# A change to a kernel

A Trainium2 kernel in Tile. Each change is traced through the code before it is run; then its result is given, and at the end why.

## The inputs

From the reference program:

~~~python
kernel_name = 'mk_adaln_d2_jaxref_r8_197e6f'
~~~

The reference program's inputs, by name, type and shape:

~~~text
L0_attn_x: float32 [16, 256, 128]
L0_attn_Wqkv: float32 [128, 384]
L0_attn_bqkv: float32 [384]
L0_attn_Wout: float32 [128, 128]
L0_attn_bout: float32 [128]
L0_attn_rel_emb: float32 [511, 8]
L0_ffn_router_w: float32 [128, 16]
L0_ffn_router_b: float32 [16]
L0_ffn_gate_up_proj: float32 [16, 128, 256]
L0_ffn_gate_up_bias: float32 [16, 256]
L0_ffn_down_proj: float32 [16, 128, 128]
L0_ffn_down_bias: float32 [16, 128]
L0_c: float32 [16, 128]
L0_wmod: float32 [128, 768]
L1_attn_Wk: float32 [128, 1024]
L1_attn_Wv: float32 [128, 1024]
L1_attn_Wo: float32 [1024, 128]
L1_attn_gate: float32 [16, 2]
L1_attn_freqs: float32 [16, 64]
L1_ffn_W_r: float32 [128, 128]
L1_ffn_W_k: float32 [128, 128]
L1_ffn_W_v: float32 [128, 128]
L1_ffn_mu_r: float32 [128]
L1_ffn_mu_k: float32 [128]
L1_c: float32 [16, 128]
L1_wmod: float32 [128, 768]
~~~

## The kernel

This version passes the check below. Parts that the changes do not touch are left out, as marked.

~~~python
import math
import struct
from contextlib import ExitStack
import concourse.bass as bass
import concourse.tile as tile
from concourse import mybir
from concourse.bass import ts
from concourse.masks import make_identity
from concourse._compat import with_exitstack
F32 = mybir.dt.float32
AF = mybir.ActivationFunctionType
ALU = mybir.AluOpType
AX = mybir.AxisListType
ENG = mybir.EngineType
IN_ORDER = {ENG.PE, ENG.DVE, ENG.Activation, ENG.Pool}
P = 128
B, T, D = 16, 256, 128
NIT = T // P
NCH = B // 2
EPS = 1e-5
NH, DH = 16, 8
NU, NS = 2, 2
NR = NU * NS
ONES = 16
QSCALE = 1.0 / math.sqrt(DH)
ROUTED = (2, 7)
NE, TOPK = 16, 4
ALPHA, LIMIT = 1.702, 7.0
GONE = -3.0e38
HD = 1024
NJ = HD // P
PHASE = 10.0
ROUND = 12582912.0
TWO_PI = 2.0 * math.pi
TWO_PI_IN = 6.283185
PI_IN = 3.1415925
TWO_PI_HI = 6.28125
TWO_PI_LO = TWO_PI - TWO_PI_HI
@with_exitstack
def tile_adaln_two_layers(ctx: ExitStack, tc: tile.TileContext, a: dict, out: bass.AP):
    nc = tc.nc
    const = ctx.enter_context(tc.tile_pool(name="const", bufs=1))
    small = ctx.enter_context(tc.tile_pool(name="small", bufs=4))
    def load(name, shape, src):
        t = const.tile(shape, F32, tag=name, name=name)
        nc.sync.dma_start(t, src)
        return t
    ident = const.tile([P, P], F32, tag="ident", name="ident")
    make_identity(nc, ident)
    neg_half4 = const.tile([P, 4], F32, tag="neg_half4", name="neg_half4")
    nc.gpsimd.memset(neg_half4, -0.5)
    neg_half = neg_half4[:, 0:NIT]
    neg_one = const.tile([P, 4], F32, tag="neg_one", name="neg_one")
    nc.gpsimd.memset(neg_one, -1.0)
    half_pi = const.tile([P, 1], F32, tag="half_pi", name="half_pi")
    ramp = const.tile([P, NE], F32, tag="ramp", name="ramp")
    inv_sqrt_t = const.tile([P, NIT], F32, tag="inv_sqrt_t", name="inv_sqrt_t")
    def later_constants():
        nc.gpsimd.memset(half_pi, math.pi / 2)
        nc.gpsimd.iota(ramp, [[-1, NE]], base=NE, channel_multiplier=0, allow_small_or_imprecise_dtypes=True)
        nc.gpsimd.iota(inv_sqrt_t, [[P, NIT]], base=1, channel_multiplier=1, allow_small_or_imprecise_dtypes=True)
        nc.gpsimd.tensor_tensor(inv_sqrt_t, inv_sqrt_t, neg_half, ALU.pow)
    setup_pool = tc.tile_pool(name="setup", bufs=1, side="right")
    setup = setup_pool.__enter__()
    cT0 = setup.tile([P, B], F32, tag="cT0", name="cT0")
    nc.sync.dma_start(cT0, a["c0T"])
    wmod0 = setup.tile([P, 6 * D], F32, tag="wmod0", name="wmod0")
    nc.sync.dma_start(wmod0, a["wmod0"])
    x = []
    for b in range(B):
        t = const.tile([P, NIT, D], F32, tag=f"x{b}", name=f"x{b}")
        x.append(t)
    def load_x(b, queue=nc.sync):
        queue.dma_start(x[b], a["x"][b].rearrange("(i p) d -> p i d", p=P))
# ... lines 75 to 91 left out
    gates = const.tile([P, NJ, 2], F32, tag="gates", name="gates")
# ... lines 93 to 100 left out
    def gated(dst, src, pool, tag):
        shape = list(dst.shape)
        sign = pool.tile(shape, F32, tag=f"{tag}_sign", name=f"{tag}_sign")
        nc.vector.tensor_scalar(sign, src, 0.0, 2.0, ALU.is_ge, ALU.mult)
        size = pool.tile(shape, F32, tag=f"{tag}_size", name=f"{tag}_size")
        nc.vector.scalar_tensor_tensor(size, sign, 1.0, src, ALU.subtract, ALU.mult)
        nc.vector.tensor_scalar(size, size, 0.25, None, ALU.max)
        nc.vector.scalar_tensor_tensor(dst, sign, 1.0, size, ALU.subtract, ALU.mult)
    mod = [const.tile([P, 6, B], F32, tag=f"mod{n}", name=f"mod{n}") for n in range(2)]
    gbT0, gaT1, gbT1 = (const.tile([P, B], F32, tag=nm, name=nm) for nm in ("gbT0", "gaT1", "gbT1"))
    def silu(n, c, pool):
        half = pool.tile([P, B], F32, tag=f"silu_half{n}", name=f"silu_half{n}")
        nc.vector.tensor_scalar(half, c, 0.5, None, ALU.mult)
        sc = pool.tile([P, B], F32, tag=f"silu{n}", name=f"silu{n}")
        nc.scalar.activation(sc, c, AF.Tanh, scale=0.5)
        nc.vector.scalar_tensor_tensor(sc, sc, 1.0, half, ALU.add, ALU.mult)
        return sc
    def modulation(n, wmod, sc, ks, psum):
        pm = psum.tile([P, len(ks), B], F32, tag="m", name=f"pmod{n}_{ks[0]}")
        for i, k in enumerate(ks):
            nc.tensor.matmul(pm[:, i, :], wmod[:, ts(k, D)], sc, start=True, stop=True)
        nc.vector.tensor_copy(mod[n][:, ks[0] : ks[-1] + 1, :], pm)
        for k in (1, 4):
            if k in ks:
                nc.vector.tensor_scalar(mod[n][:, k, :], mod[n][:, k, :], 1.0, None, ALU.add)
    def figures(c, tag):
        stats = small.tile([P, 4, nc.vector.BN_STATS_DIM], F32, tag="stats", name=f"stats_{tag}_{c}")
        mv = small.tile([P, 4, nc.vector.BN_AGGR_DIM], F32, tag="mv", name=f"mv_{tag}_{c}")
        for i in range(4):
            nc.vector.bn_stats(stats[:, i, :], x[2 * c + i // 2][:, i % 2, :])
            nc.vector.bn_aggr(mv[:, i, :], stats[:, i, :])
        return mv
    def normalizer(c, mv, pool, tag):
        rstd = pool.tile([P, 4], F32, tag=f"rstd_{tag}", name=f"rstd_{tag}_{c}")
        nc.gpsimd.tensor_scalar(rstd, mv[:, :, 1], EPS, None, ALU.add)
        nc.gpsimd.tensor_tensor(rstd, rstd, neg_half4, ALU.pow)
        off = pool.tile([P, 4], F32, tag=f"mean_{tag}", name=f"mean_{tag}_{c}")
        nc.gpsimd.tensor_tensor(off, mv[:, :, 0], neg_one, ALU.mult)
        nc.gpsimd.tensor_tensor(off, off, rstd, ALU.mult)
        return rstd, off
    def normed(c, scale_off, pool, tag, place="hn3"):
        rstd, off = scale_off
        hn = pool.tile([P, 4, D], F32, tag=place, name=f"hn_{tag}_{c}")
        for i in range(4):
            nc.scalar.activation(
                hn[:, i, :],
                x[2 * c + i // 2][:, i % 2, :],
                AF.Identity,
                bias=off[:, i : i + 1],
                scale=rstd[:, i : i + 1],
            )
        return hn
    def turned(c, hn, psum, tag):
        pt = psum.tile([P, 4, P], F32, tag="m", name=f"pln_{tag}_{c}")
        for i in range(4):
            nc.tensor.transpose(pt[:, i, :], hn[:, i, :], ident)
        return pt
    def modulated(c, pt, shift, scale, dsts):
        for k in range(2):
            b = 2 * c + k
            nc.scalar.activation(
                dsts[k],
                pt[:, 2 * k : 2 * k + 2, :].rearrange("p i t -> p (i t)"),
                AF.Identity,
                bias=mod[1][:, shift, b : b + 1],
                scale=mod[1][:, scale, b : b + 1],
            )
    with ExitStack() as moe_scope:
        moe_in = moe_scope.enter_context(tc.tile_pool(name="moe_in", bufs=1))
        hT2 = [moe_in.tile([P, 2, T], F32, tag=f"hT2_{c}", name=f"hT2_{c}") for c in range(NCH)]
        def load_moe(name, shape, src):
            t = moe_in.tile(shape, F32, tag=name, name=name)
            nc.sync.dma_start(t, src)
            return t
        w_gu = load_moe("w_gu", [P, NE, 2 * D], a["gate_up"].rearrange("e h f -> h e f"))
        b_gu = load_moe("b_gu", [P, 2, NE], a["gate_up_b"])
        w_dn = load_moe("w_dn", [P, NE, D], a["down"].rearrange("e i h -> i e h"))
        b_dn = load_moe("b_dn", [NE, D], a["down_b"])
        logits = moe_in.tile([P, 4 * NCH, NE], F32, tag="logits", name="logits")
        scores_of = moe_in.tile([P, 4 * NCH, NE], F32, tag="scores", name="scores")
        score = [scores_of[:, 4 * c : 4 * c + 4, :] for c in range(NCH)]
        logit = [logits[:, 4 * c : 4 * c + 4, :] for c in range(NCH)]
        def route(c, rt):
            m = 4 * (c - ROUTED[ROUTED.index(c) - 1] if c != ROUTED[0] else c + 1)
            lg = logits[:, 4 * c + 4 - m : 4 * c + 4, :]
            shape = [P, m, NE]
            def tl(nm):
                return rt.tile([P, m, NE], F32, tag=f"rt_{nm}", name=f"rt_{nm}_{c}")
            def tl1(nm, k=0):
                return rt.tile([P, m], F32, tag=f"rt_{nm}", name=f"rt_{nm}_{c}_{k}")
            def wide(t):
                return t.unsqueeze(2).to_broadcast(shape)
            left, top = lg, None
            for k in range(TOPK):
                yield "late"
                most = tl1(f"most{min(k, 1)}", k)
                nc.vector.tensor_reduce(most, left, AX.X, ALU.max)
                top = top if k else most
                at = tl("at")
                nc.vector.tensor_tensor(at, left, wide(most), ALU.is_equal)
                nc.vector.tensor_tensor(at, at, ramp.unsqueeze(1).to_broadcast(shape), ALU.mult)
                yield "late"
                first = tl1("first", k)
                nc.vector.tensor_reduce(first, at, AX.X, ALU.max)
                nc.vector.tensor_tensor(at, at, wide(first), ALU.is_equal)
                yield "late"
                rest = tl("left")
                nc.vector.scalar_tensor_tensor(rest, at, GONE, left, ALU.mult, ALU.add)
                left = rest
            yield "late"
            chosen = tl("chosen")
            nc.vector.tensor_tensor(chosen, left, lg, ALU.not_equal)
            e = tl("exp")
            nc.vector.tensor_tensor(e, lg, wide(top), ALU.subtract)
            nc.scalar.activation(e, e, AF.Exp)
            nc.vector.tensor_tensor(e, e, chosen, ALU.mult)
            yield "late"
            total = tl1("total")
            nc.vector.tensor_reduce(total, e, AX.X, ALU.add)
            nc.vector.reciprocal(total, total)
            nc.vector.tensor_tensor(scores_of[:, 4 * c + 4 - m : 4 * c + 4, :], e, wide(total), ALU.mult)
        cross = moe_scope.enter_context(tc.tile_pool(name="cross", bufs=2))
        wide_pool = moe_scope.enter_context(tc.tile_pool(name="wide", bufs=3))
        dram = moe_scope.enter_context(tc.tile_pool(name="moe_dram", bufs=2, space=bass.MemoryType.DRAM))
        SOME = 4
        scTs, rows_, wide = {}, {}, {}
        def spread_scores(c, psum):
            psc = psum.tile([NE, 4, P], F32, tag="m", name=f"psc_{c}")
            for i in range(4):
                nc.tensor.transpose(psc[:, i, :], score[c][:, i, :], ident)
            scTs[c] = cross.tile([NE, 2 * T], F32, tag="scT", name=f"scT_{c}")
            nc.scalar.activation(scTs[c], psc.rearrange("e i t -> e (i t)"), AF.Copy, scale=1.0 / ALPHA)
            rows_[c] = dram.tile([NE, 2 * T], F32, tag="rows", name=f"scores_{c}")
            nc.sync.dma_start(rows_[c], scTs[c])
        def widened(q):
            c, h = divmod(q, NE // SOME)
            wide[q] = wide_pool.tile([P, SOME, 2 * T], F32, tag="wide", name=f"wide_{q}")
            nc.sync.dma_start(wide[q], rows_[c][h * SOME : (h + 1) * SOME, :].partition_broadcast(P))
        with ExitStack() as scope:
            ap = scope.enter_context(tc.tile_pool(name="attn", bufs=2))
            ap1 = scope.enter_context(tc.tile_pool(name="attn1", bufs=1))
            rt = scope.enter_context(tc.tile_pool(name="route", bufs=2))
            p_m = scope.enter_context(tc.tile_pool(name="pa_m", bufs=8, space=bass.MemoryType.PSUM))
            scope.enter_context(tc.manual_schedule(engines=IN_ORDER))
            home = {"psum": p_m}
            def bank(shape, nm):
                return home["psum"].tile(shape, F32, tag="m", name=nm)
            v_aug = [ap1.tile([P, 4, NH, 32], F32, tag=f"v_aug{i}", name=f"v_aug{i}") for i in range(2)]
            maxima = [ap1.tile([P, NIT, P], F32, tag=f"maxima{i}", name=f"maxima{i}") for i in range(3)]
            SOON = B - 4
            ga = {
                some: [
                    pool.tile([P, 4 if some else SOON, D], F32, tag=f"{nm}{some}", name=f"{nm}{some}", bufs=1)
# ... lines 254 to 257 left out
            def gate_row(b, i):
                some = SOON if b >= SOON else 0
                return ga[some][i][:, b - some : b - some + 1, :].to_broadcast([P, NIT, D])
            def filled(i):
                nc.gpsimd.memset(v_aug[i], 0.0)
                nc.gpsimd.memset(v_aug[i][:, :, :, DH : DH + 1], 1.0)
            sc0 = silu(0, cT0, setup)
            def rest_of_setup():
# ... lines 266 to 268 left out
                rows = setup.tile([B, D], F32, tag="rows", name="rows")
                gated(rows, pg, setup, "rows")
                there = dram.tile([B, D], F32, tag="ga_rows", name="ga_rows", bufs=1)
# ... lines 272 to 276 left out
                bias = ap1.tile([P, D], F32, tag="bias", name="bias")
# ... lines 278 to 307 left out
            def row_maxima(n, s):
                mx = maxima[n % 3]
                for g in range(4):
                    nc.vector.tensor_reduce(mx[:, :, 32 * g + ONES], s[g], AX.X, ALU.max, negate=True)
                return mx
            def with_maxima(n, mx):
                b, r = rounds[n]
                c, k = divmod(b, 2)
                pm = bank([P, NIT, P], f"pmx_{n}")
                for i in range(NIT):
                    nc.tensor.transpose(pm[:, i, :], mx[:, i, :], ident)
                q2 = ap.tile([P, T], F32, tag="q2", name=f"q2_{n}")
                nc.vector.tensor_tensor(q2, qs[c][:, r, k, :], pm.rearrange("p i t -> p (i t)"), ALU.add)
                return q2
            def weights(n, q2):
                b, r = rounds[n]
                c, k = divmod(b, 2)
                e = ap.tile([P, 4, NIT, T], F32, tag="exp", name=f"exp_{n}")
# ... lines 326 to 339 left out
            def values(n, e):
# ... lines 341 to 355 left out
                if r == 0:
                    outs[b] = cross.tile([P, NU, T], F32, tag="o", name=f"o_{b}")
# ... lines 358 to 360 left out
                else:
                    upper = ap.tile([P, T], F32, tag="upper", name=f"upper_{n}")
                    nc.scalar.copy(upper, po)
                    nc.gpsimd.tensor_tensor(o, o, upper, ALU.add)
            def normalized(c, tag):
                stats = small.tile([P, 4, nc.vector.BN_STATS_DIM], F32, tag="stats", name=f"stats_{tag}_{c}")
                mv = small.tile([P, 4, nc.vector.BN_AGGR_DIM], F32, tag="mv", name=f"mv_{tag}_{c}")
                rstd = small.tile([P, 4], F32, tag="rstd", name=f"rstd_{tag}_{c}")
                hn = cross.tile([P, 4, D], F32, tag="hn4", name=f"hn_{tag}_{c}")
# ... lines 370 to 400 left out
            def project(c):
# ... lines 402 to 411 left out
                hT = ap.tile([P, 2, T], F32, tag="hT", name=f"hT_{c}")
                h2 = hT.rearrange("p k t -> p (k t)")
                scaled(c, hn, 0, 1, hT, "a0")
                qx = ap.tile([P, NR, 2, T], F32, tag="qx", name=f"qx_{c}")
                kx = ap.tile([P, NU, 2, T], F32, tag="kx", name=f"kx_{c}")
# ... lines 417 to 443 left out
            def attn_end(b):
# ... lines 445 to 452 left out
                inv = small.tile([P, NIT, NH], F32, tag="inv", name=f"inv_{b}")
                nc.vector.reciprocal(inv, heads_[:, :, :, DH])
                on = cross.tile([P, NIT, NH, DH], F32, tag="heads", name=f"heads_{b}")
# ... lines 456 to 462 left out
                oT = cross.tile([P, NIT, P], F32, tag="oT", name=f"oT_{b}")
# ... lines 464 to 470 left out
                y = cross.tile([P, NIT, D], F32, tag="y", name=f"y_{b}")
# ... lines 472 to 474 left out
            def routed(c):
                pl = bank([P, 4, NE], f"pl_{c}")
                h2 = hT2[c].rearrange("p k t -> p (k t)")
                for i in range(4):
                    nc.tensor.matmul(pl[:, i, :], h2[:, ts(i, P)], wr, start=True, stop=True)
                return pl
            def with_bias(c, pl):
                nc.vector.tensor_tensor(logit[c], pl, br_bc.unsqueeze(1).to_broadcast([P, 4, NE]), ALU.add)
# ... lines 483 to 496 left out
            def start(steps, rank=1):
                tasks.append([next(steps), steps, rank])
                tasks.sort(key=lambda t: t[2])
            def take_step(place, all_of_them=False):
                for t in list(tasks):
                    if t[0] == place:
                        t[0] = next(t[1], None)
                        if t[0] is None:
                            tasks.remove(t)
                        if not all_of_them:
                            return
            start(project(0), rank=0)
            take_step("dve")
# ... lines 510 to 515 left out
            def first_scores(c):
                yield "mid"
                spread_scores(c, p_m)
                if c == 0:
                    widened(0)
                    widened(1)
            q2s, es = {}, {}
            for n in range(len(rounds) + 2):
                if n < len(rounds):
# ... lines 525 to 530 left out
                    mx = row_maxima(n, s)
                else:
                    take_step("dve")
                if 1 <= n <= len(rounds):
                    es[n - 1] = weights(n - 1, q2s.pop(n - 1))
                if n >= 3 and rounds[n - 3][1] == NR - 1:
                    b = rounds[n - 3][0]
                    start(chunk_end(b // 2) if b % 2 else attn_end(b))
                if n >= 2:
                    values(n - 2, es.pop(n - 2))
                take_step("mid")
                take_step("end")
# ... lines 543 to 545 left out
                take_step("after", True)
                take_step("late")
            take_step("take", True)
        setup_pool.__exit__(None, None, None)
        late = ctx.enter_context(tc.tile_pool(name="late", bufs=1, side="right"))
        lp = ctx.enter_context(tc.tile_pool(name="norm1", bufs=2, side="right"))
        fp = ctx.enter_context(tc.tile_pool(name="figures1", bufs=NCH, side="right"))
        def load_late(name, shape, src):
            t = late.tile(shape, F32, tag=name, name=name)
            nc.sync.dma_start(t, src)
            return t
        w_k1 = load_late("w_k1", [P, HD], a["Wk"])
        w_v1 = load_late("w_v1", [P, HD], a["Wv"])
        w_assoc = load_late("w_assoc", [P, NJ, D], a["Wo"].rearrange("(j p) f -> p j f", p=P))
        with ExitStack() as scope:
            mp = scope.enter_context(tc.tile_pool(name="moe", bufs=2))
            mp3 = scope.enter_context(tc.tile_pool(name="moe3", bufs=3))
            behind = scope.enter_context(tc.tile_pool(name="behind", bufs=2))
            p_g, p_u, p_acc, p_m = (
                scope.enter_context(tc.tile_pool(name=nm, bufs=n, space=bass.MemoryType.PSUM))
                for nm, n in (("pe_g", 3), ("pe_u", 2), ("pe_acc", 2), ("pe_m", 1))
            )
            scope.enter_context(tc.manual_schedule(engines=IN_ORDER))
            N = 2 * T
            accs, work = {}, {}
            def gate_up(n):
                c, e = divmod(n, NE)
                h2 = hT2[c].rearrange("p k t -> p (k t)")
                pg = p_g.tile([P, N], F32, tag="g", name=f"pg_{n}")
                nc.tensor.matmul(pg, w_gu[:, e, 0 : 2 * D : 2], h2, start=True, stop=True)
                pu = p_u.tile([P, N], F32, tag="u", name=f"pup_{n}")
                nc.tensor.matmul(pu, w_gu[:, e, 1 : 2 * D : 2], h2, start=True, stop=True)
                g = mp3.tile([P, N], F32, tag="g", name=f"g_{n}")
                nc.vector.tensor_scalar(g, pg, b_gu[:, 0, e : e + 1], LIMIT, ALU.add, ALU.min)
                u = mp3.tile([P, N], F32, tag="u", name=f"u_{n}", bufs=4)
# ... lines 581 to 584 left out
            def act(n):
                c, e = divmod(n, NE)
                pg, u = work.pop(n)
                nc.vector.scalar_tensor_tensor(u, u, 1.0, pg, ALU.add, ALU.mult)
                nc.gpsimd.tensor_tensor(u, u, wide[n // SOME][:, n % SOME, :], ALU.mult)
                work[n] = u
            def down(n):
                c, e = divmod(n, NE)
                if e == 0:
                    accs[c] = p_acc.tile([P, N], F32, tag="acc", name=f"acc_{c}")
                    nc.tensor.matmul(accs[c], b_dn, scTs[c], start=True, stop=False)
                nc.tensor.matmul(accs[c], w_dn[:, e, :], work.pop(n), start=False, stop=(e == NE - 1))
            def chunk_end1(c):
                acc = accs.pop(c)
                pool, tag = (mp, "o") if c < NCH - 1 else (lp, "hn3")
                o = pool.tile([P, 2, T], F32, tag=tag, name=f"o_{c}")
                for k in range(2):
                    b = 2 * c + k
                    nc.scalar.activation(o[:, k, :], acc[:, ts(k, T)], AF.Identity, scale=gbT0[:, b : b + 1])
                return o
            def into_stream(c, o):
                pt = p_m.tile([P, 2, NIT, D], F32, tag="m", name=f"pmo_{c}")
                for k in range(2):
                    for i in range(NIT):
                        nc.tensor.transpose(pt[:, k, i, :], o[:, k, ts(i, P)], ident)
                for k in range(2):
                    b = 2 * c + k
                    nc.vector.tensor_tensor(x[b], pt[:, k], x[b], ALU.add)
            times = late.tile([P, T], F32, tag="v_first1", name="times")
            nc.gpsimd.iota(times, [[1, T]], base=0, channel_multiplier=0, allow_small_or_imprecise_dtypes=True)
            def prepare():
                cT1 = mp.tile([P, B], F32, tag="cT1", name="cT1", bufs=1)
                nc.sync.dma_start(cT1, a["c1T"])
                wmod1 = late.tile([P, 6 * D], F32, tag="phasor1", name="wmod1")
                nc.sync.dma_start(wmod1, a["wmod1"])
                yield
                yield
                sc1 = silu(1, cT1, behind)
                yield
                modulation(1, wmod1, sc1, tuple(range(6)), p_m)
                yield
                gated(gaT1, mod[1][:, 2, :], behind, "ga1")
                yield
                gated(gbT1, mod[1][:, 5, :], behind, "gb1")
                nc.vector.tensor_scalar(gbT1, gbT1, 0.5, None, ALU.mult)
                yield
                for p in range(NJ // 2):
                    theta = mp.tile([P, 2, T], F32, tag="theta", name=f"theta{p}", bufs=1)
# ... lines 633 to 635 left out
                    turns = mp.tile([P, 2, T], F32, tag="turns", name=f"turns{p}", bufs=1)
# ... lines 637 to 640 left out
                    for part in (TWO_PI_HI, TWO_PI_LO):
                        nc.vector.scalar_tensor_tensor(theta, turns, -part, theta, ALU.mult, ALU.add)
                        yield
                    nc.vector.tensor_scalar(rotor[:, 2 * p : 2 * p + 2, 1, :], theta, PI_IN, -PI_IN, ALU.min, ALU.max)
                    yield
                for j in range(NJ):
                    for w, i in ((w_pos, 0), (w_assoc, 1)):
                        nc.scalar.activation(w[:, j, :], w_assoc[:, j, :], AF.Copy, scale=gates[:, j, i : i + 1])
# ... lines 649 to 658 left out
                    yield
                tokens(0)
                yield
                pt = turned(0, hns.pop(0), p_m, "a1")
                yield
                into_tokens(0, pt)
                for j in range(2):
                    yield
                    turn_rotor(j)
                yield from first_steps()
            def first_steps():
                flat = hTs[0].rearrange("p k t -> p (k t)")
                for n in range(2):
                    another(late)
                    yield
                    pv = p_m.tile([P, 2, T], F32, tag="m", name=f"pv1_{n}")
                    nc.tensor.matmul(pv, w_v1[:, ts(n, P)], flat, start=True, stop=True)
                    v = late.tile([P, 2, T], F32, tag=f"v_first{n}", name=f"v_{n}")
                    nc.scalar.copy(v, pv)
                    firsts[n] = {"v": v}
                    yield
                    pk = p_m.tile([P, 2, T], F32, tag="m", name=f"pk1_{n}")
                    nc.tensor.matmul(pk, w_k1[:, ts(n, P)], flat, start=True, stop=True)
                    whole = mp.tile([P, 2, T], F32, tag="turns", name=f"whole_{n}", bufs=1)
                    nc.scalar.activation(whole, pk, AF.Copy, bias=ROUND)
                    off = whole
                    nc.vector.scalar_tensor_tensor(off, whole, ROUND, pk, ALU.subtract, ALU.subtract)
                    cs = phasor[n]
                    yield
                    nc.scalar.activation(cs[:, 1, :, 1:], off, AF.Sin, scale=-TWO_PI_IN)
                    yield
                    nc.scalar.activation(off, off, AF.Abs)
                    yield
                    nc.scalar.activation(cs[:, 0, :, 1:], off, AF.Sin, bias=half_pi, scale=-TWO_PI_IN)
                w = firsts[0]
                v2 = w["v"].unsqueeze(1).to_broadcast(both)
                bind = rotor[:, 0, :, :].unsqueeze(2).to_broadcast(both)
                w["pos"] = late.tile(both, F32, tag="bound_first", name="bound_pos_0")
                for s in range(2):
                    yield
                    nc.gpsimd.tensor_tensor(w["pos"][:, s], v2[:, s], bind[:, s], ALU.mult)
            hTs, figs, hns = {}, {}, {}
            def tokens(c):
                hns[c] = normed(c, figs.pop(c), lp, "a1")
            def into_tokens(c, pt):
                hTs[c] = lp.tile([P, 2, T], F32, tag="hT3", name=f"hT3_{c}")
                modulated(c, pt, 0, 1, [hTs[c][:, k, :] for k in range(2)])
            def turn_rotor(j):
                cos, sin = rotor[:, j, 0, :], rotor[:, j, 1, :]
                nc.scalar.activation(cos, sin, AF.Abs)
                nc.scalar.activation(cos, cos, AF.Sin, bias=half_pi, scale=-1.0)
                nc.scalar.activation(sin, sin, AF.Sin)
            both = [P, 2, 2, T]
            firsts = {}
            phasor = []
            def another(pool):
                i = len(phasor)
                phasor.append(pool.tile([P, 2, 2, T + 1], F32, tag=f"phasor{i}", name=f"phasor{i}"))
                nc.gpsimd.memset(phasor[i][:, :, :, 0:1], 0.0)
            rotor = late.tile([P, NJ, 2, T], F32, tag="rotor", name="rotor")
            w_pos = late.tile([P, NJ, D], F32, tag="w_pos", name="w_pos")
            rest_r, rest_k = (late.tile([P, 1], F32, tag=f"rest_{n}", name=f"rest_{n}") for n in "rk")
            wr_before, wk_before = (late.tile([P, D], F32, tag=f"w{n}_before", name=f"w{n}_before") for n in "rk")
            ready = prepare()
            home.update(psum=p_m)
            def last_end():
                c = NCH - 1
                for place in attn_end(2 * c + 1):
                    yield
                    if place != "end":
                        yield
                mv = figures(c, "f0")
                yield
                f = normalizer(c, mv, small, "f0")
                yield
                yield
# ... lines 735 to 741 left out
                with_bias(c, pl)
                yield from route(c, behind)
            tasks.append([None, last_end(), 1])
            def go_on():
                for t in tasks[:1]:
                    try:
                        next(t[1])
                    except StopIteration:
                        tasks.remove(t)
            total = NCH * NE
            for n in range(total + 4):
                if n < total:
                    gate_up(n)
                if 1 <= n <= total:
# ... lines 756 to 767 left out
                if e == 7 and 1 <= c < NCH - 1:
                    spread_scores(c + 1, p_m)
                if n % SOME == 0 and n + 2 * SOME < total:
                    widened(n // SOME + 2)
                if n >= 1:
                    go_on()
                if n > 2 * NE:
                    next(ready, None)
                if n == total:
                    assert next(ready, None) is None
    with ExitStack() as scope:
        hp = scope.enter_context(tc.tile_pool(name="holo", bufs=2))
        hp1 = scope.enter_context(tc.tile_pool(name="holo1", bufs=1))
        p_mem, p_keep, ps_m, p_out, p_x = (
            scope.enter_context(tc.tile_pool(name=nm, bufs=n, space=bass.MemoryType.PSUM))
            for nm, n in (("ph_mem", 1), ("ph_keep", 1), ("ph_m", 2), ("ph_out", 1), ("ph_x", 2))
        )
        scope.enter_context(tc.manual_schedule(engines=IN_ORDER))
        two_ones = struct.unpack("<f", struct.pack("<I", 0x3F803F80))[0]
        keep_words = p_keep.tile([P, 4, T // 2], F32, tag="keep", name="keep")
# ... lines 788 to 790 left out
        another(hp1)
        pos, work = {}, firsts
        steps = [(c, j) for c in range(NCH) for j in range(NJ)]
        def projected(n):
            c, j = steps[n]
            hT = hTs[c].rearrange("p k t -> p (k t)")
            pk = ps_m.tile([P, 2 * T], F32, tag="m", name=f"pk1_{n}")
            pv = ps_m.tile([P, 2 * T], F32, tag="m", name=f"pv1_{n}")
            whole = hp.tile([P, 2 * T], F32, tag="whole", name=f"whole_{n}")
            v = hp.tile([P, 2, T], F32, tag="v", name=f"v_{n}")
            def keys():
                nc.tensor.matmul(pk, w_k1[:, ts(j, P)], hT, start=True, stop=True)
                nc.scalar.activation(whole, pk, AF.Copy, bias=ROUND)
            def values():
                nc.tensor.matmul(pv, w_v1[:, ts(j, P)], hT, start=True, stop=True)
                nc.scalar.copy(v.rearrange("p k t -> p (k t)"), pv)
# ... lines 807 to 809 left out
        def phases(n):
            w = work[n]
            off = hp.tile([P, 2, T], F32, tag="off", name=f"off_{n}")
            flat = off.rearrange("p k t -> p (k t)")
            nc.vector.scalar_tensor_tensor(flat, w["whole"], ROUND, w["pk"], ALU.subtract, ALU.subtract)
            cs = phasor[n % 3]
            nc.scalar.activation(cs[:, 1, :, 1:], off, AF.Sin, scale=-TWO_PI_IN)
            nc.scalar.activation(off, off, AF.Abs)
            nc.scalar.activation(cs[:, 0, :, 1:], off, AF.Sin, bias=half_pi, scale=-TWO_PI_IN)
        def rot(n):
            return rotor[:, steps[n][1], :, :].unsqueeze(2).to_broadcast(both)
        def binders(n):
            w = work[n]
            v2 = w["v"].unsqueeze(1).to_broadcast(both)
            for nm, bind in (("pos", rot(n)), ("assoc", phasor[n % 3][:, :, :, 0:T])):
                if nm not in w:
                    w[nm] = hp.tile(both, F32, tag=f"bound_{nm}", name=f"bound_{nm}_{n}")
                    nc.gpsimd.tensor_tensor(w[nm], v2, bind, ALU.mult)
        def summed(n, nm, dst):
            nc.vector.tensor_tensor_scan(
                dst.rearrange("p s k t -> p (s k t)"),
                keep.rearrange("p s t -> p (s t)"),
                work[n][nm].rearrange("p s k t -> p (s k t)"),
                0.0,
                ALU.mult,
                ALU.add,
            )
        def out_project(n, i, w, m):
            c, j = steps[n]
            if c not in pos:
                pos[c] = p_out.tile([P, 2 * T], F32, tag="out", name=f"pout_{c}")
            for k in range(2):
                nc.tensor.matmul(
                    pos[c],
                    w[:, j, :],
                    m[:, k, :, :].rearrange("p k t -> p (k t)"),
                    start=(j == 0 and i == 0 and k == 0),
                    stop=(j == NJ - 1 and i == (n < len(steps) - 1) and k == 1),
                )
        def gated_out(c):
            po = pos.pop(c)
            o = hp.tile([P, 2, T], F32, tag="oT3", name=f"oT3_{c}")
            for k in range(2):
                b = 2 * c + k
                nc.scalar.activation(o[:, k, :], po[:, ts(k, T)], AF.Identity, scale=gaT1[:, b : b + 1])
            return o
        def with_tokens_first(c, o, nm, home=None):
            pool, tag = home or (p_x, "m")
            pt = pool.tile([P, 2, NIT, D], F32, tag=tag, name=f"{nm}_{c}")
            for k in range(2):
                for i in range(NIT):
                    nc.tensor.transpose(pt[:, k, i, :], o[:, k, ts(i, P)], ident)
            return pt
        def into_stream(b, pt):
            for i in range(NIT):
                nc.vector.scalar_tensor_tensor(
                    x[b][:, i, :], pt[:, i, :], inv_sqrt_t[:, i : i + 1], x[b][:, i, :], ALU.mult, ALU.add
                )
        shifted = []
        for i in range(2):
            t = hp1.tile([P, 2, T + 1], F32, tag=f"shifted{i}", name=f"shifted{i}")
            nc.gpsimd.memset(t[:, :, 0:1], 0.0)
            shifted.append(t)
        mix = {}
        def mixed(c, w_now, w_before, nm, p=None):
            hz = shifted[c % 2]
            if p is None:
                p = p_x.tile([P, 2, T], F32, tag="m", name=f"{nm}_{c}")
            nc.tensor.matmul(p, w_now, hz[:, :, 1:], start=True, stop=False)
            nc.tensor.matmul(p, w_before, hz[:, :, 0:T], start=False, stop=True)
            mix[c] = p
        def mix_means(c):
            total, less = (hp.tile([P, 4], F32, tag=f"{nm}_f1", name=f"{nm}_f1_{c}") for nm in ("total", "less"))
            unused = hp.tile([P, D], F32, tag="unused", name=f"unused_{c}", bufs=1)
            for i in range(4):
                nc.scalar.activation(unused, x[2 * c + i // 2][:, i % 2, :], AF.Copy, accum_out=total[:, i : i + 1])
            nc.scalar.activation(less, total, AF.Copy, scale=-1.0 / D)
            mix[c] = unused, less
        def mix_figures(c):
            unused, less = mix[c]
            off = hp.tile([P, 4], F32, tag="off_f1", name=f"off_f1_{c}")
            for i in range(4):
                nc.scalar.activation(
                    unused,
                    x[2 * c + i // 2][:, i % 2, :],
                    AF.Square,
                    bias=less[:, i : i + 1],
                    accum_out=off[:, i : i + 1],
                )
            mix[c] = less, off
        def mix_spread(c):
            less, off = mix[c]
            rstd = hp.tile([P, 4], F32, tag="rstd_f1", name=f"rstd_f1_{c}")
            nc.gpsimd.tensor_scalar(rstd, off, 1.0 / D, EPS, ALU.mult, ALU.add)
            nc.gpsimd.tensor_tensor(rstd, rstd, neg_half4, ALU.pow)
            nc.gpsimd.tensor_tensor(less, less, rstd, ALU.mult)
            mix[c] = rstd, less
        def mix_norm(c):
            mix[c] = normed(c, mix[c], hp, "f1", "hn_f1")
        def mix_tokens(c):
            hz = shifted[c % 2]
            modulated(c, mix[c], 3, 4, [hz[:, k, 1:] for k in range(2)])
        def mix_squares(c):
            ka = hp.tile([P, 2, T], F32, tag="ka", name=f"ka_{c}")
            nc.scalar.activation(ka, mix[c], AF.Relu)
            nc.scalar.activation(ka, ka, AF.Square)
            mix[c, "ka"] = ka
        def mix_sigmoid(c):
            r = hp.tile([P, 2, T], F32, tag="r", name=f"r_{c}")
            nc.scalar.activation(r, mix[c], AF.Tanh, scale=0.5)
            for k in range(2):
                half = gbT1[:, 2 * c + k : 2 * c + k + 1]
                nc.scalar.activation(r[:, k, :], r[:, k, :], AF.Identity, bias=half, scale=half)
            mix[c, "r"] = r
        def mix_values(c, pv=None):
            if pv is None:
                pv = p_x.tile([P, 2, T], F32, tag="m", name=f"pv2_{c}")
            nc.tensor.matmul(pv, w_v, mix.pop((c, "ka")), start=True, stop=True)
            mix[c] = pv
        def mix_gated(c, k):
            pv, r = mix[c], mix[c, "r"]
            nc.vector.tensor_tensor(r[:, k, :], pv[:, k, :], r[:, k, :], ALU.mult)
        def mix_out(b, pt):
            nc.vector.tensor_tensor(x[b], pt, x[b], ALU.add)
            nc.sync.dma_start(out[b].rearrange("(i p) d -> p i d", p=P), x[b])
        def last_half(b, o, psum):
            k = b % 2
            hz = shifted[(b // 2) % 2][:, k, :]
            def bank(nm, shape=(P, NIT, D)):
                return psum.tile(list(shape), F32, tag="m", name=f"{nm}_last{k}")
            def tile_(nm, shape=(P, T)):
                return hp1.tile(list(shape), F32, tag=f"{nm}_last{k}", name=f"{nm}_last{k}")
# ... lines 942 to 945 left out
            stats = tile_("stats", (P, NIT, nc.vector.BN_STATS_DIM))
            mv = tile_("mv", (P, NIT, nc.vector.BN_AGGR_DIM))
            for i in range(NIT):
                nc.vector.bn_stats(stats[:, i, :], x[b][:, i, :])
                nc.vector.bn_aggr(mv[:, i, :], stats[:, i, :])
            yield
            rstd, off = tile_("rstd", (P, NIT)), tile_("off", (P, NIT))
            nc.gpsimd.tensor_tensor(off, mv[:, :, 0], neg_one[:, 0:NIT], ALU.mult)
            nc.gpsimd.tensor_scalar(rstd, mv[:, :, 1], EPS, None, ALU.add)
            nc.gpsimd.tensor_tensor(rstd, rstd, neg_half, ALU.pow)
            nc.gpsimd.tensor_tensor(off, off, rstd, ALU.mult)
            yield
            hn = tile_("hn", (P, NIT, D))
            for i in range(NIT):
                nc.scalar.activation(
                    hn[:, i, :], x[b][:, i, :], AF.Identity, bias=off[:, i : i + 1], scale=rstd[:, i : i + 1]
                )
            pln = bank("pln")
# ... lines 964 to 990 left out
            py = bank("py2")
            for i in range(NIT):
                nc.tensor.transpose(py[:, i, :], r[:, ts(i, P)], ident)
            mix_out(b, py)
            yield
        last = len(steps) - 1
        binders(0)
        for n in range(last + 2):
            c, j = divmod(n, NJ)
            now = c - 1 if 1 <= c <= NCH - 1 and j >= 2 else None
            mixing = now is not None
            gone = c - 2 if c >= 2 else None
            if n + 2 <= last:
                projected(n + 2)
            if n == 0:
                pt = with_tokens_first(NCH - 1, o, "pmo")
            if j == 4 and c + 1 < NCH:
                into_tokens(c + 1, pt_tokens)
            if gone is not None and j == 1:
                mix_sigmoid(gone)
            if mixing and j == 5:
# ... lines 1012 to 1016 left out
            if n <= last:
                mem = p_mem.tile(both, F32, tag="mem", name=f"mem_{n}")
                m_pos = hp.tile(both, F32, tag="m_pos", name=f"m_pos_{n}")
                m_assoc = hp.tile(both, F32, tag="sum_assoc", name=f"sum_assoc_{n}", bufs=3)
                work[n]["m"] = m_assoc
                if n:
                    summed(n, "assoc", m_assoc)
                summed(n, "pos", mem)
                nc.vector.tensor_tensor(m_pos, mem, rot(n), ALU.mult)
                if n == 0:
                    summed(n, "assoc", m_assoc)
            if 1 <= n <= last + 1:
                m = work.pop(n - 1)["m"]
                nc.gpsimd.tensor_tensor(m, m, phasor[(n - 1) % 3][:, :, :, 1:], ALU.mult)
            if n + 1 <= last:
                binders(n + 1)
            if 1 <= n <= last + 1:
                out_project(n - 1, 1, w_assoc, m)
                if n == last + 1:
                    out_project(last, 0, w_pos, m_pos)
                if j == 0:
                    o = gated_out(c - 1)
            if n + 2 <= last:
                phases(n + 2)
            if n + 2 < NJ:
                turn_rotor(n + 2)
            if n < last:
                out_project(n, 0, w_pos, m_pos)
            if n == 0:
                for k in range(2):
                    b = 2 * (NCH - 1) + k
                    nc.vector.tensor_tensor(x[b], pt[:, k], x[b], ALU.add)
            if n == 1:
                mv = figures(NCH - 1, "a1")
            if n == 2:
                figs[NCH - 1] = normalizer(NCH - 1, mv, fp, "a1")
            if j == 0 and 1 <= c < NCH:
                pho = with_tokens_first(c - 1, o, "pho")
            if j == 1 and gone is not None:
                mix_values(gone)
            if j in (1, 2) and c:
                into_stream(2 * (c - 1) + j - 1, pho[:, j - 1])
            if j == 1 and c + 1 < NCH and n > 1 or n == 2:
                tokens(c + 1)
            if mixing and j == 2:
                mix_means(now)
            if j == 3 and c + 1 < NCH:
                pt_tokens = turned(c + 1, hns.pop(c + 1), p_x, "a1")
            if mixing and j == 3:
                mix_figures(now)
            if gone is not None and j in (3, 4):
                mix_gated(gone, j - 3)
            if mixing and j == 4:
                mix_spread(now)
            if mixing and j == 5:
                mix[now] = turned(now, mix[now], p_x, "f1")
            if gone is not None and j == 5:
                py = with_tokens_first(gone, mix.pop((gone, "r")), "py2")
            if gone is not None and j in (6, 7):
                mix_out(2 * gone + j - 6, py[:, j - 6])
            if mixing and j == 6:
                mixed(now, wk_now, wk_before, "pk2")
            if mixing and j == 7 and n < last:
                mixed(now, wr_now, wr_before, "pr2")
        gone = NCH - 2
        left = p_mem.tile(both, F32, tag="mem", name="left")
        halves = [last_half(2 * (NCH - 1) + k, o, (p_x, ps_m)[k]) for k in range(2)]
        for part in range(6):
            for half in halves:
                next(half)
            if part == 0:
                mixed(gone, wr_now, wr_before, "pr2", left[:, 0])
                mix_sigmoid(gone)
                mix_values(gone, left[:, 1])
            if part == 1:
                for k in range(2):
                    mix_gated(gone, k)
                py = with_tokens_first(gone, mix.pop((gone, "r")), "py2", (p_out, "out"))
            if part == 2:
                for k in range(2):
                    mix_out(2 * gone + k, py[:, k])
def _layout(inputs):
# ... lines 1099 to 1101 left out
    def at_heads(v):
        o = np.zeros(v.shape[:-1] + (NU, 4, 32), f)
        v = v.reshape(v.shape[:-1] + (NU, NS, 4, DH))
        for s in range(NS):
            o[..., :, :, s * DH : (s + 1) * DH] = v[..., :, s, :, :]
        return o
    of_head = np.zeros((4, 32, NS), f)
    for s in range(NS):
        of_head[:, s * DH : (s + 1) * DH, s] = 1.0
    def paired(v):
        return v.reshape(v.shape[:-1] + (NU, NS, 4, DH)).swapaxes(-3, -2).reshape(v.shape)
# ... lines 1113 to 1154 left out
def kernel(**inputs):
# ... lines 1156 to 1161 left out
    for name, v in _layout(inputs).items():
        arrays[f"in_{name}_dram"] = v
        args[name] = nc.dram_tensor(
            f"in_{name}_dram", v.shape, _mybir.dt.from_np(v.dtype), kind="ExternalInput"
        ).ap()
    out = nc.dram_tensor("out_0_dram", (B, T, D), F32, kind="ExternalOutput").ap()
# ... lines 1168 to 1172 left out
~~~

## The check

Each version is built for the chip and then run in the instruction-level simulator with its race detector on. The run must end, and the outputs must be finite and agree with the reference within bounds. A version can fail by a data race, a semaphore race, a deadlock, NaN or inf, wrong values, a read of memory that it has not written, or a refusal by the build. The simulator fills memory that was never written with NaN and refuses most reads of bytes that still belong to an earlier tile. Tile gives a tile its slot at its first write; tiles of one tag take their slots in the order in which the code first writes them, while other ready work may be reordered; a deadlock over slots is found when the kernel is built.

## Change 1, to the kernel above

~~~diff
--- before.py
+++ after.py
@@ -560,7 +560,7 @@
         with ExitStack() as scope:
             mp = scope.enter_context(tc.tile_pool(name="moe", bufs=2))
             mp3 = scope.enter_context(tc.tile_pool(name="moe3", bufs=3))
-            behind = scope.enter_context(tc.tile_pool(name="behind", bufs=2))
+            behind = scope.enter_context(tc.tile_pool(name="behind", bufs=1))
             p_g, p_u, p_acc, p_m = (
                 scope.enter_context(tc.tile_pool(name=nm, bufs=n, space=bass.MemoryType.PSUM))
                 for nm, n in (("pe_g", 3), ("pe_u", 2), ("pe_acc", 2), ("pe_m", 1))
@@ -662,7 +662,7 @@
                 pt = turned(0, hns.pop(0), p_m, "a1")
                 yield
                 into_tokens(0, pt)
-                for j in range(2):
+                for j in range(NJ):
                     yield
                     turn_rotor(j)
                 yield from first_steps()
@@ -692,11 +692,14 @@
                     nc.scalar.activation(cs[:, 0, :, 1:], off, AF.Sin, bias=half_pi, scale=-TWO_PI_IN)
                 w = firsts[0]
                 v2 = w["v"].unsqueeze(1).to_broadcast(both)
-                bind = rotor[:, 0, :, :].unsqueeze(2).to_broadcast(both)
-                w["pos"] = late.tile(both, F32, tag="bound_first", name="bound_pos_0")
-                for s in range(2):
-                    yield
-                    nc.gpsimd.tensor_tensor(w["pos"][:, s], v2[:, s], bind[:, s], ALU.mult)
+                for nm, bind in (
+                    ("pos", rotor[:, 0, :, :].unsqueeze(2).to_broadcast(both)),
+                    ("assoc", phasor[0][:, :, :, 0:T]),
+                ):
+                    w[nm] = late.tile(both, F32, tag=f"bound_first_{nm}", name=f"bound_{nm}_0")
+                    for s in range(2):
+                        yield
+                        nc.gpsimd.tensor_tensor(w[nm][:, s], v2[:, s], bind[:, s], ALU.mult)
             hTs, figs, hns = {}, {}, {}
             def tokens(c):
                 hns[c] = normed(c, figs.pop(c), lp, "a1")
@@ -822,9 +825,8 @@
             w = work[n]
             v2 = w["v"].unsqueeze(1).to_broadcast(both)
             for nm, bind in (("pos", rot(n)), ("assoc", phasor[n % 3][:, :, :, 0:T])):
-                if nm not in w:
-                    w[nm] = hp.tile(both, F32, tag=f"bound_{nm}", name=f"bound_{nm}_{n}")
-                    nc.gpsimd.tensor_tensor(w[nm], v2, bind, ALU.mult)
+                w[nm] = hp.tile(both, F32, tag=f"bound_{nm}", name=f"bound_{nm}_{n}")
+                nc.gpsimd.tensor_tensor(w[nm], v2, bind, ALU.mult)
         def summed(n, nm, dst):
             nc.vector.tensor_tensor_scan(
                 dst.rearrange("p s k t -> p (s k t)"),
@@ -878,16 +880,16 @@
             nc.tensor.matmul(p, w_now, hz[:, :, 1:], start=True, stop=False)
             nc.tensor.matmul(p, w_before, hz[:, :, 0:T], start=False, stop=True)
             mix[c] = p
-        def mix_means(c):
-            total, less = (hp.tile([P, 4], F32, tag=f"{nm}_f1", name=f"{nm}_f1_{c}") for nm in ("total", "less"))
+        def mix_means(c, pool=hp):
+            total, less = (pool.tile([P, 4], F32, tag=f"{nm}_f1", name=f"{nm}_f1_{c}") for nm in ("total", "less"))
             unused = hp.tile([P, D], F32, tag="unused", name=f"unused_{c}", bufs=1)
             for i in range(4):
                 nc.scalar.activation(unused, x[2 * c + i // 2][:, i % 2, :], AF.Copy, accum_out=total[:, i : i + 1])
             nc.scalar.activation(less, total, AF.Copy, scale=-1.0 / D)
             mix[c] = unused, less
-        def mix_figures(c):
+        def mix_figures(c, pool=hp):
             unused, less = mix[c]
-            off = hp.tile([P, 4], F32, tag="off_f1", name=f"off_f1_{c}")
+            off = pool.tile([P, 4], F32, tag="off_f1", name=f"off_f1_{c}")
             for i in range(4):
                 nc.scalar.activation(
                     unused,
@@ -897,9 +899,9 @@
                     accum_out=off[:, i : i + 1],
                 )
             mix[c] = less, off
-        def mix_spread(c):
+        def mix_spread(c, pool=hp):
             less, off = mix[c]
-            rstd = hp.tile([P, 4], F32, tag="rstd_f1", name=f"rstd_f1_{c}")
+            rstd = pool.tile([P, 4], F32, tag="rstd_f1", name=f"rstd_f1_{c}")
             nc.gpsimd.tensor_scalar(rstd, off, 1.0 / D, EPS, ALU.mult, ALU.add)
             nc.gpsimd.tensor_tensor(rstd, rstd, neg_half4, ALU.pow)
             nc.gpsimd.tensor_tensor(less, less, rstd, ALU.mult)
@@ -994,7 +996,6 @@
             mix_out(b, py)
             yield
         last = len(steps) - 1
-        binders(0)
         for n in range(last + 2):
             c, j = divmod(n, NJ)
             now = c - 1 if 1 <= c <= NCH - 1 and j >= 2 else None
@@ -1038,18 +1039,19 @@
                     o = gated_out(c - 1)
             if n + 2 <= last:
                 phases(n + 2)
-            if n + 2 < NJ:
-                turn_rotor(n + 2)
             if n < last:
                 out_project(n, 0, w_pos, m_pos)
             if n == 0:
                 for k in range(2):
                     b = 2 * (NCH - 1) + k
                     nc.vector.tensor_tensor(x[b], pt[:, k], x[b], ALU.add)
-            if n == 1:
-                mv = figures(NCH - 1, "a1")
-            if n == 2:
-                figs[NCH - 1] = normalizer(NCH - 1, mv, fp, "a1")
+            if n == 3:
+                mix_means(NCH - 1, fp)
+            if n == 4:
+                mix_figures(NCH - 1, fp)
+            if n == 5:
+                mix_spread(NCH - 1, fp)
+                figs[NCH - 1] = mix.pop(NCH - 1)
             if j == 0 and 1 <= c < NCH:
                 pho = with_tokens_first(c - 1, o, "pho")
             if j == 1 and gone is not None:
~~~

### Trace

1. The diff in order.
   - `behind` goes from bufs=2 to bufs=1, so every tag in it (silu, gated, `rt_*`) has one slot.
   - `prepare` turns all NJ=8 rotors instead of 2.
   - `first_steps` also builds `w["assoc"]` for step 0 from `phasor[0]`, with `late` tags `bound_first_pos` and `bound_first_assoc`.
   - `binders` loses its `if nm not in w` guard.
   - `mix_means`, `mix_figures` and `mix_spread` take a pool argument.
   - `binders(0)` goes, and so do `turn_rotor(n + 2)` and the `figures`/`normalizer` pair at n=1 and n=2. Calls on `fp` at n=3, 4, 5 replace that pair.

2. Users of `behind` in the printed lines: `silu(1, cT1, behind)`, `gated(gaT1, ..., behind, "ga1")`, `gated(gbT1, ..., behind, "gb1")`, and `yield from route(c, behind)` in `last_end`. Does silu need two slots? It has `silu_half1` and `silu1`, one tile each on different tags; the in-place STT on `sc` names a single tile. One slot each is enough. `gated` has `ga1_sign`, `ga1_size`, `gb1_sign`, `gb1_size`, one tile per tag. Enough too.

3. `route(7, behind)`: `ROUTED.index(7)` is 1, so m = 4*(7-2) = 20 and tiles are [P,20,16]. Tags by tile: `rt_most0` has one tile (k=0); `rt_most1` has three (k=1,2,3); `rt_at` four; `rt_first` four; `rt_left` four; `rt_chosen`, `rt_exp`, `rt_total` one each. Each tag with several tiles must be run by hand.

4. `rt_at`: at k=1 the new tile is first written by `tensor_tensor(at, left, wide(most), ALU.is_equal)`. Its inputs are `left` and `most`, not the old `at`. The old `at` was last read by the k=0 STT into `rest`, issued earlier on VectorE. The slot is released before it is needed.

5. `rt_first` and `rt_most1`: the new `first` is written by a reduce of the new `at`; the old one was last read by the k-1 `is_equal`. The new `most` at k=2 is a reduce of `left`; the old one was last read by the k=1 `is_equal`. `top` lives to the `subtract`, but it is `rt_most0`, which has no second tile. All three survive one slot.

6. `rt_left`: `rest = tl("left")`, then `nc.vector.scalar_tensor_tensor(rest, at, GONE, left, ALU.mult, ALU.add)`, then `left = rest`.
   - k=0: `left` is `lg`, a slice of `logits` in `moe_in`. The write of rest0 takes the single slot. Fine.
   - k=1: `left` is rest0. `tl("left")` makes rest1, the same tag and pool, first written by this very STT, whose in1 is rest0. The slot for rest1 is needed before the STT can be placed. The slot belongs to rest0 until all accessors of rest0 are done, and this STT is one of them.
   - With bufs=2 rest1 takes the other slot, and k=2 takes rest0's slot after the k=1 STT. With bufs=1 there is no other slot.
   Can another order save it? No: the release waits on the instruction that waits on the release. The tile differs, so this is not an in-place write of one tile. The cycle holds on every schedule.

7. Is this route really executed in this scope? `tasks.append([None, last_end(), 1])`, and `go_on()`, called for each n >= 1 up to 131, advances it until it ends. The steps in `last_end` that are partly left out lead to `with_bias(c, pl)` and then `yield from route(c, behind)`, both printed. The logits of chunk 7 have to be routed before its experts (n from 112), so the generator goes beyond k=1. The other route calls use `rt`, still bufs=2, in lines left out.

8. New yields in `prepare`: 6 from rotors and 2 from the assoc halves. `next(ready, None)` runs for n=33 to 128, 96 times, before `assert next(ready, None) is None`. Printed yields come to about 45 with some loops partly left out (`prepare`), so the total cannot be formed exactly and no finding rests on it.

9. Space. In the MoE scope `late` gains one [P,2,2,256] fp32 tile, 4096 B. `fp` gains four tags of 8 slots, 32 B each after padding, 1024 B. `behind` loses one copy: four 1280 B tiles make 5120 B, four 80 B tiles padded to 96 make 384 B, and six 64 B tiles make 384 B, 5888 B in all. Net change in that scope is about -768 B. The holo scope carries +5120 B with no offset; its full total cannot be formed from the printed lines.

10. Assoc for step 0: `phasor[0][:, :, :, 0:T]` reads column 0, written by the memset in `another`, and columns 1 to 255 of both halves, written by the two Sin activations before the final loop of `first_steps`. `v2` is `firsts[0]["v"]`. Operands are SBUF on GpSimd, legal. `work = firsts` gives `summed(0, "assoc", ...)` and `summed(0, "pos", mem)` their names. At n=0 `binders(1)` creates both for step 1, whose `v` is in `firsts[1]`, so dropping the guard loses nothing.

11. Rotors: `turn_rotor(j)` for j=2..7 now runs after the theta loop has written the sine slots of `rotor`. `half_pi` belongs to `later_constants`, already needed for j=0. Each rotor turns once, since the other call is removed.

12. Figures for chunk 7: x[14] and x[15] get their MoE sum at n=0. n=3 sums rows and makes less = -mean; n=4 gives the sum of squares about the mean; n=5 gives rstd = (off/128 + EPS)^-0.5 and less = -mean*rstd. That pair matches `normalizer`'s `(rstd, off)`. `tokens(7)` runs at c=6, j=1, well after. `mixing` is false while c=0, so `mix[7]` collides with nothing, and `pop` clears it. The shared `unused` slot is last read by ScalarE in queue order before the next mix starts.

13. Weighing: the arithmetic moves in steps 10 to 12 are sound as printed. The certain fault is step 6, a one-slot tag whose second tile is written by the instruction that reads the first. It is in the MoE scope, before the holo scope, and a slot cycle is found when the kernel is built. The uncounted yields and the holo space are only possible faults. The forecast is a deadlock over the `rt_left` slot at k=1 of `route(7, behind)`.

Verdict before the run: it deadlocks (chance of passing: 3 in 100).

### Result

The version deadlocked.

~~~text
DeadlockException: Deadlock detected!
Tile rt_left_7_4932 (needed by I-4933, InstTensorScalarPtr from kernel.py::208) is waiting for a slot of tag 'rt_left' of pool 'behind' (bufs=1); all of that tag's slots are held by rt_left_7_4866.
Tile wide_9_4996 (needed by I-4997, InstDMACopy from kernel.py::238) is waiting for a slot of tag 'wide' of pool 'wide' (bufs=3); all of that tag's slots are held by wide_6_4761, wide_7_4838, wide_8_4930.
Tile pg_27_4968 (needed by I-4969, InstMatmult from kernel.py::575) is waiting for a slot of tag 'g' of pool 'pe_g' (bufs=3); all of that tag's slots are held by pg_24_4917, pg_25_4934, pg_26_4952.
If the tiles on a line above must be live at the same time, raise bufs= for their tag or give some of them another tag.
  line 1170, in kernel: with _tile.TileContext(nc) as tc:
~~~

## Trying a fix

Step 6 already found it: rt_left_7_4932, needed by I-4933, waits for the one slot of `rt_left` in `behind`, held by rt_left_7_4866, its own input. The lines for wide_9_4996 and pg_27_4968 are likely consequences. Reusing `left` after k=0 needs no second slot.

~~~diff
--- before.py
+++ after.py
@@ -205,5 +205,5 @@
                 nc.vector.tensor_tensor(at, at, wide(first), ALU.is_equal)
                 yield "late"
-                rest = tl("left")
+                rest = left if k else tl("left")
                 nc.vector.scalar_tensor_tensor(rest, at, GONE, left, ALU.mult, ALU.add)
                 left = rest
~~~

One `rt_left` tile now serves all four rounds. Round 0 still writes a new tile, so `lg` survives for `chosen`; later rounds overwrite `left` element by element on VectorE, as `into_stream` does with `x[b]`. No slot or yield is added, and step 9's estimate of -768 B in the MoE scope stands. The uncounted yields remain a risk, but passing is likely. Chance of passing: 85 in 100.

The patched version passed the check.

The run confirms that one slot is enough once rounds k=1 to 3 write `left` in place; the patched version was not run on a chip. The patch cures the fault for the check and adds no order across engines, since the reads and the writes of `left` all stand in VectorE's order. It gives up no part of the change.

## Why change 1 failed

Two tiles of one tag that are live at one instruction need two slots: Tile gives a tile its slot at its first write, and the message shows that an input still to be read keeps its own. Before the change the same line was safe, because `bufs=2` of `behind` let the tiles alternate: at k=1 the new `rest` took the second slot, and from k=2 on it took the slot of the tile before `left`, already read.

On a chip. The build stops while the instructions are being ordered, so no program exists and nothing reaches a chip.

The trace in hindsight. The forecast of the trace was right, and step 6 decided it. Steps 3 to 5 recount correctly: m = 20, and `rt_at`, `rt_first` and `rt_most1` never need two live tiles.

Step 12 has a false detail: the `unused` slot "is last read by ScalarE". It is never read; `mix_means` and `mix_figures` only write it.

Step 7 rested on left-out lines for the other route calls that use `rt`. Step 8 had only an estimate of the yields, and its `assert` proves little, since a bare `yield` also hands back None. Step 9 left the holo space open. The patched version keeps the added yields, the added tiles and the moved figures, so its pass settles these doubts; none was a fault.

To carry over. When a pool is cut to one slot, check each tag for an old tile that is still accessed by the first write of the new one, as with `left` and `rest`, or by a later instruction. Where the first write of the new tile itself accesses the old one, the tag needs a second slot, another tag for one of the tiles, or a write in place where the operation allows it. A tag whose old tile has its last access before the first write of the new one can keep one slot.
